# A change to a kernel

A Trainium2 kernel in Tile for eight cores. Each change is traced through the code before it is run; then its result is given, and at the end why.

## The inputs

From the reference program:

~~~python
kernel_name = 'mk_recurrent_d1_jaxref_r4_f74a61'
~~~

The reference program's inputs, by name, type and shape, before any split over the cores:

~~~text
L0_attn_x: bfloat16 [16, 512, 256]
L0_attn_W_down: bfloat16 [256, 128]
L0_attn_b_down: bfloat16 [128]
L0_attn_W_in: bfloat16 [128, 512]
L0_attn_conv_w: bfloat16 [256, 4]
L0_attn_conv_b: bfloat16 [256]
L0_attn_W_x: bfloat16 [256, 64]
L0_attn_W_dt: bfloat16 [32, 256]
L0_attn_b_dt: bfloat16 [256]
L0_attn_A_log: bfloat16 [256, 16]
L0_attn_D_skip: bfloat16 [256]
L0_attn_W_out: bfloat16 [256, 128]
L0_attn_ln_g: bfloat16 [128]
L0_attn_ln_b: bfloat16 [128]
L0_attn_W_up: bfloat16 [128, 256]
L0_attn_b_up: bfloat16 [256]
L0_ffn_gate: bfloat16 [256, 8]
L0_ffn_W1: bfloat16 [8, 256, 512]
L0_ffn_b1: bfloat16 [8, 512]
L0_ffn_W2: bfloat16 [8, 512, 256]
L0_ffn_b2: bfloat16 [8, 256]
~~~

## The kernel

This version passes the check below.

~~~python
from contextlib import ExitStack
from concourse import mybir, bass
from concourse.masks import make_identity
AF = mybir.ActivationFunctionType
Op = mybir.AluOpType
AX = mybir.AxisListType
BF = mybir.dt.bfloat16
F32 = mybir.dt.float32
ET = mybir.EngineType
D = 256
BD = 128
NST = 16
E = 8
H = 512
L = 512
NB = 2
T = NB * L
SEGS = ((0, 0, 512, 4, 512, 0), (1, 0, 384, 4, 384, 0), (1, 384, 128, 16, 130, 2))
UNITS = [(si, ng, d) for si, (_, _, _, gn, _, _) in enumerate(SEGS) for ng in range(NST // gn) for d in range(2)]
NU = len(UNITS)
CS = 0.25
FUNITS = [(0, (e,)) for e in range(E)] + [(1, (e,)) for e in range(E)] + [(2, (0, 1, 2, 3)), (2, (4, 5, 6, 7))]
DVE_BX = (0, 1)
ORDER = (
    "S< ST11 GC0 HP XT2p WPBa XT3p EC XT2v GA0 CV00p XT3v ST12 GT0 WXB GD0 CV01p CV00a WXD ST13 GB0 CV01a XP0p S> T< G3p0 XP0v G3v0 "
    "DT00p XD0 ST1a PB0 GW0 W.1 DT00a DT01p RS1 PB1 DT01a GP0 DX00 W.0 GP1 BX00 T> BL.0 SH1 GPa0 NM1 BX01 EX.0.0 XG.0 G0a EX.0.1 DX01 "
    "F1.0.0 GPa1 LL S.0a F1.0.1 R.0.0 XG.1 EX.0.2 F1.0.2 R.0.1 F1.0.3 BL.1 EX.0.3 BX02 XG.2 R.0.2 F1.1.0 BX.1 EX.1.0 F1.1.1 CL.0 R.0.3 "
    "F1.1.2 S.0 EX.1.1 F1.1.3 XG.3 R.1.0 F2.0 CL.1 EX.1.2 R.1.1 TWv EX.1.3 BX.2 BL.2 C.0 R.1.2 EX.2.0 F1.2.0 S.1 R.1.3 W.5 F1.2.1 "
    "EX.2.1 F1.2.2 W.3 R.2.0 F1.2.3 EX.2.2 W.4 F2.1 R.2.1 W.2 EX.2.3 LC R.2.2 W.6 EX.3.0 BX.3 W.7 Y.0 S.2 R.2.3 EX.3.1 G0b F1.3.0 "
    "EX.3.2 BNt R.3.0 EX.3.3 F1.3.1 BNe LG1 XG.4 BL.3 R.3.1 F1.3.2 C.1 LGa BNd R.3.2 F1.3.3 EX.4.0 GA1 CL.2 Y.1 R.3.3 BX.4 BNh EX.4.1 "
    "F2.2 S.3 GT1 EX.4.2 EX.4.3 EX.5.0 CV1p EX.5.1 XG.5 F1.4.0 EX.5.2 Z01p R.4.0 F1.4.1 EX.5.3 C.2 CV0p R.4.1 BX.5 A< F1.4.2 GB1 Y.2 "
    "R.4.2 C.3 CV0a Z00p CV1a F1.4.3 S.4 CL.3 Z01a Y.3 Z00a XG.7 R.4.3 F2.3 A> EX.6.0 BX.6 XPp EX.6.1 F1.5.0 XPv S.5 G3p1 R.5.0 XD1 "
    "F1.5.1 EX.6.2 DT0p F1.5.2 R.5.1 D< DT1p BL.4 XG.6 R.5.2 DT0a F1.5.3 DT1a F2.4 C.4 BX.7 R.5.3 D> DZ.8 DX C.5 Y.4 EX.6.3 G3v1 S.6 "
    "F1.6.0 CL.4 EX.7.0 Y.5 R.6.0 EX.7.1 GW1 TWg BL.5 F1.6.1 EX.7.2 F1.6.2 BX.8 R.6.1 TBp F1.6.3 TBv G1a R.6.2 F2.5 EX.7.3 DZ.9 C.6 "
    "R.6.3 G1b EX.8.0 BX.9 EX.8.1 F1.7.0 S.7 Y.6 EX.8.2 R.7.0 EX.8.3 F1.7.1 EX.9.0 F1.7.2 R.7.1 F1.7.3 XG.9 BL.6 EX.9.1 F2.6 R.7.2 "
    "EX.9.2 XG.8 DZ.10 S.8 R.7.3 EX.9.3 EX.10.0 BX.10 F1.8.0 EX.10.1 F1.8.1 R.8.0 F1.8.2 EX.10.2 F1.8.3 R.8.1 C.7 F2.7 EX.10.3 R.8.2 "
    "EX.11.0 K.8 CL.5 S.9 XG.11 R.8.3 G< Z11p Z10p F1.9.0 BX.11 Y.7 R.9.0 Z11a Z10a F1.9.1 YZ.0 GS.0 F1.9.2 F1.9.3 R.9.1 F2.8 K.9 C.8 "
    "XG.12 G> BL.7 C.9 R.9.2 BX.12 S.10 EX.11.1 O.0 CL.6 R.9.3 Y.8 SQ.0 Y.9 EX.11.2 EX.11.3 V.0 XG.10 EX.12.0 K.10 C.10 LN.0 S.11 Y.10 "
    "BX.13 EX.12.1 F1.10.0 EX.12.2 F1.10.1 R.10.0 EX.12.3 F1.10.2 R.10.1 F1.10.3 EX.13.0 F2.9 R.10.2 MC.0 XG.13 BL.8 EX.13.1 K.11 S.12 "
    "R.10.3 U.0 EX.13.2 F1.11.0 BX.14 UA.0 F1.11.1 R.11.0 F1.11.2 EX.13.3 F1.11.3 R.11.1 F2.10 EX.14.0 P.0 R.11.2 K.12 C.11 XG.14 "
    "EX.14.1 T.0 R.11.3 C.12 CL.7 EX.14.2 F1.12.0 EX.14.3 BX.15 S.13 Y.11 OB.0 F1.12.1 R.12.0 Y.12 EX.15.0 F1.12.2 R.12.1 EX.15.1 "
    "F1.12.3 BC.0 R.12.2 F2.11 DZ.16 K.13 EX.15.2 S.14 BX.16 R.12.3 EX.15.3 F1.13.0 EX.16.0 F1.13.1 R.13.0 F1.13.2 EX.16.1 F1.13.3 "
    "R.13.1 F2.12 C.13 EX.16.2 R.13.2 DZ.17 CL.8 K.14 EX.16.3 S.15 XG.15 Y.13 R.13.3 EX.16.4 F1.14.0 EX.16.5 F1.14.1 XG.16 F1.14.2 "
    "R.14.0 EX.16.6 F1.14.3 F2.13 R.14.1 C.14 EX.16.7 XG.17 K.15 R.14.2 C.15 EX.17.0 Y.14 S.16 R.14.3 F1.15.0 EX.17.1 BX.17 Y.15 R.15.0 "
    "ST.0 EX.17.2 F1.15.1 EX.17.3 F1.15.2 F1.15.3 R.15.1 F2.14 EX.17.4 R.15.2 EX.17.5 YZ.1 R.15.3 F1.16.0 EX.17.6 F1.16.1 C.16 R.16.0 "
    "O.1 EX.17.7 F1.16.2 SQ.1 S.17a Y.16 R.16.1 R.16.2 V.1 F1.16.3 LN.1 F2.15 C.17a R.16.3 MC.1 H< S.17 U.1 F1.17.0 UA.1 Y.17a R.17.0 "
    "F1.17.1 GS.1 C.17 F1.17.2 R.17.1 P.1 Y.17 H> T.1 YZ.2 O.2 OB.1 SQ.2 F1.17.3 BC.1 R.17.2 V.2 F2.16 LN.2 R.17.3 MC.2 I< U.2 F2.17 "
    "UA.2 GS.2 P.2 T.2 OB.2 BC.2 ST.1 ST.2 "
)
ESET = "natural_log_exp_and_others"
def input_shard_spec():
    return {"L0_attn_x": (("core_a", "core_b", "hbm"), None, None),
            "L0_ffn_W1": (("core_a", "core_b", "hbm"), None, None),
            "L0_ffn_b1": (("core_a", "core_b", "hbm"), None)}
def kernel(tc, ins, outs):
    nc = tc.nc
    v, s, g, pe, sy = nc.vector, nc.scalar, nc.gpsimd, nc.tensor, nc.sync
    ins = {k: a[tuple(slice(None) for _ in a.shape)] for k, a in ins.items()}
    out = outs[0][:, :, :]
    P = "L0_attn_"
    xbc_d = nc.dram_tensor("xbc_d", (NB, 32, L), BF)
    gt_d = nc.dram_tensor("gt_d", (NB, E, L), BF)
    with ExitStack() as es:
        cp = es.enter_context(tc.sbuf_pool(name="const", bufs=1))
        wk = es.enter_context(tc.sbuf_pool(name="work", bufs=2))
        pp = es.enter_context(tc.psum_pool(name="ps", bufs=1))
        es.enter_context(tc.manual_schedule(engines={ET.PE, ET.Activation, ET.DVE, ET.Pool, ET.SP}))
        def mm(dtype=F32, shape=(128, 512)):
            return pp.tile(list(shape), dtype, name="mm", tag="mm", bufs=4)
        def dep(a, b):
            tc.add_manual_dep(a.ins, b.ins.name, mybir.DependencyInfo(mybir.DependencyClass.Sync, mybir.DependencyReason.DATA), reason="order")
        x_sb = cp.tile([128, 8, D], BF, name="x_sb")
        xsrc = ins[P + "x"].rearrange("b (j p) d -> p (b j) d", p=128)
        w_in = cp.tile([128, 512], BF, name="w_in")
        gate = cp.tile([128, 2, E], BF, name="gate")
        convw = wk.tile([128, 256, 4], BF, name="convw", tag="yz", bufs=1)
        w_down = cp.tile([128, 2, BD], BF, name="w_down")
        vec = cp.tile([128, 11], BF, name="vec")
        w_x = cp.tile([128, 2, 64], BF, name="w_x")
        w_dt = cp.tile([32, 256], BF, name="w_dt")
        alog = cp.tile([128, 2, NST], BF, name="alog")
        w1 = [cp.tile([128, E, H], BF, name=f"w1_{i}") for i in range(2)]
        w1o = wk.tile([128, 2, H], BF, name="w1o", tag="xg", bufs=3)
        w2 = [cp.tile([128, 4, D], BF, name=f"w2_{e}") for e in range(E)]
        b1o = cp.tile([1, H], BF, name="b1o")
        b2r = cp.tile([8, D], BF, name="b2r")
        w_out = cp.tile([128, 2, BD], BF, name="w_out")
        w_up = cp.tile([128, D], BF, name="w_up")
        w2s = ins["L0_ffn_W2"].rearrange("e (k p) d -> p e k d", p=128)
        def ld(o, i):
            sy.dma_start(out=o, in_=i)
        def load_expert(e):
            ld(w2[e][:], w2s[:, e])
        es.enter_context(nc.allow_non_contiguous_dma(reason="per-partition vectors"))
        ld(x_sb[:, 0:2, :], xsrc[:, 0:2, :])
        s.dma_start(out=x_sb[:, 2:4, :], in_=xsrc[:, 2:4, :])
        ld(w1o[:], ins["L0_ffn_W1"].rearrange("e (k p) h -> p (e k) h", p=128))
        s.dma_start(out=x_sb[:, 4:6, :], in_=xsrc[:, 4:6, :])
        ld(b1o[:], ins["L0_ffn_b1"])
        ld(x_sb[:, 6:8, :], xsrc[:, 6:8, :])
        ld(alog[:], ins[P + "A_log"].rearrange("(k p) n -> p k n", p=128))
        ld(w_down[:], ins[P + "W_down"].rearrange("(k p) m -> p k m", p=128))
        ld(w_in[:], ins[P + "W_in"])
        ld(convw[:].rearrange("p d k -> p (d k)"), ins[P + "conv_w"].flatten().unsqueeze(0).to_broadcast([128, 1024]))
        ld(gate[:], ins["L0_ffn_gate"].rearrange("(k p) e -> p k e", p=128))
        ld(vec[:, 0:1], ins[P + "b_down"].unsqueeze(1))
        ld(vec[:, 1:3], ins[P + "conv_b"].rearrange("(k p) -> p k", p=128))
        ld(w_x[:], ins[P + "W_x"].rearrange("(k p) m -> p k m", p=128))
        ld(w_dt[:], ins[P + "W_dt"])
        ld(vec[:, 3:5], ins[P + "b_dt"].rearrange("(k p) -> p k", p=128))
        ld(b2r[:], ins["L0_ffn_b2"])
        def load_late():
            ld(vec[:, 5:7], ins[P + "D_skip"].rearrange("(k p) -> p k", p=128))
            ld(vec[:, 7:8], ins[P + "ln_g"].unsqueeze(1))
            ld(vec[:, 8:9], ins[P + "ln_b"].unsqueeze(1))
            ld(vec[:, 9:11], ins[P + "b_up"].rearrange("(k p) -> p k", p=128))
            ld(w_out[:], ins[P + "W_out"].rearrange("(k p) m -> p k m", p=128))
            ld(w_up[:], ins[P + "W_up"])
        ident = cp.tile([128, 128], BF, name="ident")
        make_identity(nc, ident[:])
        ones = cp.tile([128, 512], BF, name="ones")
        eps = cp.tile([128, 1], F32, name="eps")
        mhalf = cp.tile([128, 4], F32, name="mhalf")
        g.memset(mhalf[:], -0.5)
        hp = cp.tile([128, NB, 4 + L], BF, name="hp")
        inv128 = cp.tile([128, 128], BF, name="inv128")
        dA = [cp.tile([128, 2080], F32, name=f"dA{i}") for i in range(3)]
        v.memset(eps[:], 1e-5)
        v.memset(ones[:], 1.0)
        v.memset(hp[:, :, 0:4], 0.0)
        v.memset(inv128[:], 1.0 / BD)
        neg = cp.tile([128, 128], BF, name="neg")
        r64 = cp.tile([1, 128], BF, name="r64")
        v.memset(neg[:], -1.0 / D)
        v.memset(r64[:], 1.0 / (D * CS))
        ncs = cp.tile([128, 1], BF, name="ncs")
        v.memset(ncs[:], -CS)
        for t in dA:
            v.memset(t[:, 0:2048].rearrange("p (n t) -> p n t", n=4)[:, :, 0:1], 0.0)
        s.preload_act_table_set(ESET)
        def warm(n):
            w = mm()
            for _ in range(n):
                pe.matmul(w[:], lhsT=ones[:, 0:128], rhs=ones[:], start=True, stop=True)
        st = cp.tile([128, 8, 6], F32, name="st")
        mv = cp.tile([128, 8, 2], F32, name="mv")
        rstd = cp.tile([128, 8], F32, name="rstd")
        sd = cp.tile([128, 8], F32, name="sd")
        every = cp.tile([128, 8 * 4 * D], BF, name="every")
        xn = every[:, 0:8 * D].rearrange("p (j d) -> p j d", j=8)
        xnT = cp.tile([128, 2, T], BF, name="xnT")
        xT = every[:, 8 * D:8 * D + 2 * T].rearrange("p (k t) -> p k t", k=2)
        vecf = cp.tile([128, 11], F32, name="vecf")
        wk4 = cp.tile([128, 4, 256], BF, name="wk4")
        def transposes(src, j2):
            pt = mm(BF, (128, 2, 2, 128))
            for jj in range(2):
                for k in range(2):
                    pe.transpose(pt[:, k, jj, :], src[:, 2 * j2 + jj, 128 * k:128 * k + 128], ident[:])
            return pt
        def evac(eng, dst, j2, pt):
            o, i = dst[:, :, 256 * j2:256 * j2 + 256], pt[:].rearrange("p k j t -> p k (j t)")
            if eng is s:
                s.copy(o, i)
            else:
                v.tensor_copy(out=o, in_=i)
        def stats(*js):
            for j in js:
                v.bn_stats(out=st[:, j, :], in_=x_sb[:, j, :])
        def aggr(b):
            for j in range(4 * b, 4 * b + 4):
                v.bn_aggr(out=mv[:, j, :], in_=st[:, j, :])
        nb = cp.tile([128, 8], F32, name="nb")
        def shift(b):
            c = slice(4 * b, 4 * b + 4)
            v.scalar_tensor_tensor(out=nb[:, c], in0=mv[:, c, 0], scalar=-1.0, in1=rstd[:, c], op0=Op.mult, op1=Op.mult)
            v.tensor_scalar(out=nb[:, c], in0=nb[:, c], scalar1=CS, scalar2=None, op0=Op.add)
        def norm(eng, *js):
            for j in js:
                if eng is s:
                    s.activation(xn[:, j, :], x_sb[:, j, :], AF.Identity, bias=nb[:, j:j + 1], scale=rstd[:, j:j + 1])
                else:
                    eng.tensor_scalar(out=xn[:, j, :], in0=x_sb[:, j, :], scalar1=rstd[:, j:j + 1], scalar2=nb[:, j:j + 1],
                                      op0=Op.mult, op1=Op.add)
        w1p = wk.tile([128, 2, H], BF, name="w1p", tag="xg", bufs=3)
        w1ps = {}
        def w1_prep(i):
            w1ps[i] = pp.tile([128, L], F32, name="w1ps", tag=f"oacc{i}")
            p, c = w1ps[i][:].rearrange("p (k h) -> p k h", k=2), slice(256 * i, 256 * i + 256)
            pe.matmul(p, lhsT=ident[:], rhs=w1o[:, :, c], start=True, stop=False)
            for kk in range(2):
                pe.matmul(p, lhsT=neg[:], rhs=w1o[:, kk, c].unsqueeze(1).to_broadcast([128, 2, 256]), start=False, stop=False)
            pe.matmul(p, lhsT=r64[:], rhs=b1o[:, c].unsqueeze(1).to_broadcast([1, 2, 256]), start=False, stop=True)
        def w1_bcast(cc, i):
            cc.remote_dma_broadcast_einops(w1[i][:], w1p[:, i, :], remote_sem=cc.sems[i], repeat="R p f -> S p R f")
            cc.wait_inc(cc.sems[i], 16, acquire=[w1[i][:]])
        xc = cp.tile([128, 2, NB, L], BF, name="xc")
        zs = cp.tile([128, 2, NB, L], BF, name="zs")
        dt = cp.tile([128, 2, NB, L], BF, name="dt")
        dtx = cp.tile([128, 2, NB, L], BF, name="dtx")
        xd = cp.tile([64, NB, L], BF, name="xd")
        def down(b, eng):
            ph = mm()
            for k in range(2):
                pe.matmul(ph[:], lhsT=w_down[:, k, :], rhs=xnT[:, k, L * b:L * b + L], start=(k == 0), stop=(k == 1))
            if eng is s:
                s.activation(hp[:, b, 4:4 + L], ph[:], AF.Identity, bias=vecf[:, 0:1])
            else:
                v.tensor_scalar(out=hp[:, b, 4:4 + L], in0=ph[:], scalar1=vecf[:, 0:1], scalar2=None, op0=Op.add)
        def dtxmul(b, d):
            v.tensor_tensor(out=dtx[:, d, b, :], in0=dt[:, d, b, :], in1=xc[:, d, b, :], op=Op.mult)
        cs = cp.tile([128, E], F32, name="cs")
        lgt = cp.tile([128, 8, E], F32, name="lgt")
        lg1 = cp.tile([128, 4, E], F32, name="lg1")
        t8 = cp.tile([128, 8, E], F32, name="t8")
        u8 = cp.tile([128, 8, E], F32, name="u8")
        mx = cp.tile([128, 8, 8], F32, name="mx")
        sm = cp.tile([128, 8], F32, name="sm")
        s2 = cp.tile([128, 8], F32, name="s2")
        gb = cp.tile([128, NB, 4, E], BF, name="gb")
        gbc = [cp.tile([128, E, L], BF, name=f"gbc{b}") for b in range(NB)]
        gT = cp.tile([8, NB, L], BF, name="gT")
        sel8 = cp.tile([8, 2, 128], BF, name="sel8")
        sel = cp.tile([64, 4, 128], BF, name="sel")
        B8 = [128, 8, E]
        ps = {}
        def logits(b):
            ps["lg", b] = pp.tile([128, 5, E], F32, name="lg", tag="y0") if b == 0 else mm(F32, (128, 5, E))
            for j in range(4):
                for k in range(2):
                    pe.matmul(ps["lg", b][:, j, :], lhsT=xT[:, k, L * b + 128 * j:L * b + 128 * j + 128], rhs=gate[:, k, :],
                              start=(k == 0), stop=(k == 1))
            if b == 0:
                for k in range(2):
                    pe.matmul(ps["lg", b][:, 4, :], lhsT=ones[:, 0:128], rhs=gate[:, k, :], start=(k == 0), stop=(k == 1))
        def gate_logit(b):
            c, B4 = slice(4 * b, 4 * b + 4), [128, 4, E]
            if b == 0:
                v.tensor_copy(out=cs[:], in_=ps["lg", 0][:, 4, :])
            v.tensor_tensor(out=t8[:, c], in0=mv[:, c, 0:1].to_broadcast(B4), in1=cs[:].unsqueeze(1).to_broadcast(B4), op=Op.mult)
            v.tensor_tensor(out=lgt[:, c], in0=lg1[:] if b else ps["lg", 0][:, 0:4, :], in1=t8[:, c], op=Op.subtract)
            v.tensor_tensor(out=lgt[:, c], in0=lgt[:, c], in1=rstd[:, c].unsqueeze(2).to_broadcast(B4), op=Op.mult)
        def gate_max(b):
            c, B4 = slice(4 * b, 4 * b + 4), [128, 4, E]
            for j in range(4 * b, 4 * b + 4):
                v.max(out=mx[:, j, :], in_=lgt[:, j, :])
            v.tensor_tensor(out=t8[:, c], in0=lgt[:, c], in1=mx[:, c, 0:1].to_broadcast(B4), op=Op.subtract)
            v.tensor_tensor(out=lgt[:, c], in0=lgt[:, c], in1=mx[:, c, 1:2].to_broadcast(B4), op=Op.is_ge)
        def gate_tanh():
            s.activation(t8[:, 0:4], t8[:, 0:4], AF.Tanh, scale=0.5)
        def gate_untanh():
            f = lambda t: t[:, 0:4].rearrange("p a b -> p (a b)")
            v.tensor_scalar(out=u8[:, 0:4], in0=t8[:, 0:4], scalar1=-1.0, scalar2=1.0, op0=Op.mult, op1=Op.add)
            v.reciprocal(out=u8[:, 0:4], in_=u8[:, 0:4])
            v.scalar_tensor_tensor(out=f(t8), in0=f(t8), scalar=1.0, in1=f(u8), op0=Op.add, op1=Op.mult)
        def gate_norm(b):
            c, B4 = slice(4 * b, 4 * b + 4), [128, 4, E]
            v.reduce_sum(out=sm[:, c], in_=t8[:, c], axis=AX.X)
            v.tensor_tensor(out=t8[:, c], in0=t8[:, c], in1=lgt[:, c], op=Op.mult)
            v.reduce_sum(out=s2[:, c], in_=t8[:, c], axis=AX.X)
            v.scalar_tensor_tensor(out=sm[:, c], in0=sm[:, c], scalar=1e-12, in1=s2[:, c], op0=Op.mult, op1=Op.max)
            v.reciprocal(out=sm[:, c], in_=sm[:, c])
            v.tensor_tensor(out=gb[:, b], in0=t8[:, c], in1=sm[:, c].unsqueeze(2).to_broadcast(B4), op=Op.mult)
        def gate_turn(b):
            ps["gt", b] = mm(BF, (8, L))
            for j in range(4):
                pe.transpose(ps["gt", b][:, 128 * j:128 * j + 128], gb[:, b, j, :], ident[:])
        def gate_bc(b, e0, e1):
            ld(gbc[b][:, e0:e1], gt_d[b, e0:e1].unsqueeze(0).to_broadcast([128, e1 - e0, L]))
        Am = cp.tile([128, 2, NST], F32, name="Am")
        diagD = cp.tile([128, 2, 128], BF, name="diagD")
        carry = cp.tile([128, 2, NST], BF, name="carry")
        ypsum = {}
        bcs = {}
        bxs = {}
        hts = {}
        hcs = {}
        def geo(u):
            si, ng, d = UNITS[u]
            b, t0, n, gn, w, pad = SEGS[si]
            return si, ng, d, b, t0, n, gn, w, pad
        def view(t, u):
            _, _, _, _, _, n, gn, w, pad = geo(u)
            return t[:, 0:gn * w].rearrange("p (n t) -> p n t", n=gn)
        def bcload(si, ng, which, i0=0, i1=None):
            b, t0, n, gn, w, pad = SEGS[si]
            i1 = i1 or gn
            key = (si, ng, which)
            if key not in bcs:
                bcs[key] = wk.tile([128, 2048], BF, name="bt" if which == 0 else "ct")
            o = bcs[key][:, 0:gn * n].rearrange("p (n t) -> p n t", n=gn)[:, i0:i1]
            n0 = 16 * which + ng * gn
            ld(o, xbc_d[b, n0 + i0:n0 + i1, t0:t0 + n].unsqueeze(0).to_broadcast([128, i1 - i0, n]))
        def bcview(si, ng, which):
            b, t0, n, gn, w, pad = SEGS[si]
            return bcs[(si, ng, which)][:, 0:gn * n].rearrange("p (n t) -> p n t", n=gn)
        def dazero(u):
            _, _, _, _, _, n, gn, w, pad = geo(u)
            v.memset(view(dA[u % 3], u)[:, :, 0:max(pad, 1)], 0.0)
        def exps(u, i0=0, i1=None):
            si, ng, d, b, t0, n, gn, w, pad = geo(u)
            o = view(dA[u % 3], u)
            c0 = 0 if pad else 1
            for i in range(i0, i1 or gn):
                s.activation(o[:, i, pad + c0:pad + n], dt[:, d, b, t0 + c0:t0 + n], AF.Exp, scale=Am[:, d, ng * gn + i:ng * gn + i + 1])
        def bmul(u, eng, i0=0, i1=None):
            si, ng, d, b, t0, n, gn, w, pad = geo(u)
            i1 = i1 or gn
            if i0 == 0:
                bxs[u] = wk.tile([128, 2080], BF, name="bx", bufs=3)
            eng.tensor_tensor(out=view(bxs[u], u)[:, i0:i1, pad:pad + n],
                              in0=dtx[:, d, b, t0:t0 + n].unsqueeze(1).to_broadcast([128, i1 - i0, n]),
                              in1=bcview(si, ng, 0)[:, i0:i1], op=Op.mult)
        def scan(u, i0=0, i1=None):
            si, ng, d, b, t0, n, gn, w, pad = geo(u)
            i1 = i1 or gn
            if i0 == 0:
                hts[u] = wk.tile([128, 2080], BF, name="ht")
                if pad:
                    v.tensor_copy(out=view(bxs[u], u)[:, :, 0:pad], in_=carry[:, d, :].unsqueeze(2).to_broadcast([128, NST, pad]))
            f = lambda t: t[:, i0 * w:i1 * w]
            v.tensor_tensor_scan(out=f(hts[u]), data0=f(dA[u % 3]), data1=f(bxs[u]), initial=0.0, op0=Op.mult, op1=Op.add)
        def keep(u):
            si, ng, d, b, t0, n, gn, w, pad = geo(u)
            if si == 1:
                v.tensor_copy(out=carry[:, d, ng * gn:ng * gn + gn], in_=view(hts[u], u)[:, :, n - 1])
        def cmul(u, i0=0, i1=None):
            si, ng, d, b, t0, n, gn, w, pad = geo(u)
            i1 = i1 or gn
            if i0 == 0:
                hcs[u] = wk.tile([128, 2048], BF, name="hc", tag="hc", bufs=2)
            o = hcs[u][:, 0:gn * n].rearrange("p (n t) -> p n t", n=gn)
            v.tensor_tensor(out=o[:, i0:i1], in0=view(hts[u], u)[:, i0:i1, pad:pad + n], in1=bcview(si, ng, 1)[:, i0:i1], op=Op.mult)
        def ysum(u, i0=0, i1=None):
            si, ng, d, b, t0, n, gn, w, pad = geo(u)
            i1 = i1 or gn
            if t0 == 0 and ng == 0 and i0 == 0:
                ypsum[(b, d)] = pp.tile([128, L], F32, name=f"y{d}", tag=f"y{d}")
            yp = ypsum[(b, d)][:, t0:t0 + n]
            if ng == 0 and i0 == 0:
                pe.matmul(yp, lhsT=diagD[:, d, :], rhs=xc[:, d, b, t0:t0 + n], start=True, stop=False)
            hv = hcs[u][:, 0:gn * n].rearrange("p (n t) -> p n t", n=gn)
            for i in range(i0, i1):
                pe.matmul(yp, lhsT=ident[:], rhs=hv[:, i, :], start=False, stop=(ng * gn + i == NST - 1))
        oacc = {}
        xgs = {}
        hss = {}
        phs = {}
        def fgeo(f):
            si, ex = FUNITS[f]
            b, t0, n = SEGS[si][0:3]
            return b, t0, n, ex, len(ex)
        def xgate(f, eng):
            b, t0, n, ex, ne = fgeo(f)
            xgs[f] = wk.tile([128, 2 * L], BF, name="xg", bufs=3)
            if ne == 1:
                eng.tensor_tensor(out=xgs[f][:, 0:2 * n].rearrange("p (k t) -> p k t", k=2), in0=xnT[:, :, L * b + t0:L * b + t0 + n],
                                  in1=gbc[b][:, ex[0], t0:t0 + n].unsqueeze(1).to_broadcast([128, 2, n]), op=Op.mult)
            else:
                o = xgs[f][:, 0:2 * n * ne].rearrange("p (k e t) -> p k e t", k=2, e=ne)
                for k in range(2):
                    eng.tensor_tensor(out=o[:, k], in0=xnT[:, k, L * b + t0:L * b + t0 + n].unsqueeze(1).to_broadcast([128, ne, n]),
                                      in1=gbc[b][:, ex[0]:ex[0] + ne, t0:t0 + n], op=Op.mult)
        def ffn1(f, m):
            b, t0, n, ex, ne = fgeo(f)
            ph = phs[f, m] = mm()
            xv = xgs[f][:, 0:2 * n * ne].rearrange("p (k e t) -> p k e t", k=2, e=ne)
            for i, e in enumerate(ex):
                for k in range(2):
                    pe.matmul(ph[:, n * i:n * i + n], lhsT=w1[m // 2][:, e, 256 * k + 128 * (m % 2):256 * k + 128 * (m % 2) + 128], rhs=xv[:, k, i],
                              start=(k == 0), stop=(k == 1))
        def relu(f, m):
            b, t0, n, ex, ne = fgeo(f)
            if m == 0:
                hss[f] = wk.tile([128, 4, L], BF, name="hs", tag="hs", bufs=2)
            s.activation(hss[f][:, m, 0:n * ne], phs[f, m][:, 0:n * ne], AF.Relu)
        def ffn2(f):
            b, t0, n, ex, ne = fgeo(f)
            if ex[0] == 0:
                if t0 == 0:
                    oacc[b] = [pp.tile([128, L], F32, name=f"oacc{dh}", tag=f"oacc{dh}") for dh in range(2)]
                for dh in range(2):
                    pe.matmul(oacc[b][dh][:, t0:t0 + n], lhsT=b2r[:, 128 * dh:128 * dh + 128], rhs=gT[:, b, t0:t0 + n], start=True, stop=False)
            for i, e in enumerate(ex):
                for k in range(4):
                    for dh in range(2):
                        pe.matmul(oacc[b][dh][:, t0:t0 + n], lhsT=w2[e][:, k, 128 * dh:128 * dh + 128], rhs=hss[f][:, k, n * i:n * i + n],
                                  start=False, stop=(e == E - 1 and k == 3))
        wo_c = cp.tile([128, 2, BD], BF, name="wo_c")
        wom = cp.tile([128, 2], F32, name="wom")
        wup_g = cp.tile([128, D], BF, name="wup_g")
        biasT = cp.tile([128, 2], F32, name="biasT")
        def tw_g():
            g.tensor_scalar(out=wup_g[:], in0=w_up[:], scalar1=vecf[:, 7:8], scalar2=None, op0=Op.mult)
        def tw_v():
            v.reduce_sum(out=wom[:], in_=w_out[:], axis=AX.X)
            v.tensor_scalar(out=wom[:], in0=wom[:], scalar1=1.0 / BD, scalar2=None, op0=Op.mult)
            for k in range(2):
                v.tensor_scalar(out=wo_c[:, k], in0=w_out[:, k], scalar1=wom[:, k:k + 1], scalar2=None, op0=Op.subtract)
        def tb_p():
            ps["tb"] = mm(F32, (128, 2))
            for dh in range(2):
                pe.matmul(ps["tb"][:, dh:dh + 1], lhsT=w_up[:, 128 * dh:128 * dh + 128], rhs=vec[:, 8:9], start=True, stop=True)
        def tb_a():
            for dh in range(2):
                s.activation(biasT[:, dh:dh + 1], ps["tb"][:, dh:dh + 1], AF.Identity, bias=vecf[:, 9 + dh:10 + dh])
        gsT = [cp.tile([128, 2, L], BF, name=f"gsT{b}") for b in range(1)] * 2
        tl = {0: {}, 1: {}, 2: {}}
        def gsilu(si):
            b, t0, n = SEGS[si][0:3]
            for dh in range(2):
                s.activation(gsT[b][:, dh, t0:t0 + n], oacc[b][dh][:, t0:t0 + n], AF.Silu)
        def fin_yz(si):
            b, t0, n = SEGS[si][0:3]
            yz = tl[si]["yz"] = wk.tile([128, 2, L], BF, name="yz", tag="yz", bufs=1)
            for d in range(2):
                v.tensor_tensor(out=yz[:, d, 0:n], in0=ypsum[(b, d)][:, t0:t0 + n], in1=zs[:, d, b, t0:t0 + n], op=Op.mult)
        def fin_out(si):
            n, t = SEGS[si][2], tl[si]
            t["pm"] = mm()
            for d in range(2):
                pe.matmul(t["pm"][:, 0:n], lhsT=wo_c[:, d, :], rhs=t["yz"][:, d, 0:n], start=(d == 0), stop=(d == 1))
        def fin_sq(si):
            n, t = SEGS[si][2], tl[si]
            t["mc"] = wk.tile([128, L], BF, name="mc", bufs=1)
            t["sq"] = wk.tile([128, L], BF, name="sq", bufs=1)
            s.activation(t["sq"][:, 0:n], t["pm"][:, 0:n], AF.Square)
            s.copy(t["mc"][:, 0:n], t["pm"][:, 0:n])
        def fin_var(si):
            n, t = SEGS[si][2], tl[si]
            t["pv"] = mm()
            pe.matmul(t["pv"][:, 0:n], lhsT=inv128[:], rhs=t["sq"][:, 0:n], start=True, stop=True)
        def fin_ln(si):
            n, t = SEGS[si][2], tl[si]
            rs = t["rs"] = wk.tile([128, L], F32, name="rs", bufs=1)
            s.activation(rs[:, 0:n], t["pv"][:, 0:n], AF.Ln, bias=eps[:])
            s.activation(rs[:, 0:n], rs[:, 0:n], AF.Exp, scale=-0.5)
        def fin_mc(si):
            n, t = SEGS[si][2], tl[si]
            t["mcn"] = wk.tile([128, L], BF, name="mcn", bufs=1)
            v.tensor_tensor(out=t["mcn"][:, 0:n], in0=t["mc"][:, 0:n], in1=t["rs"][:, 0:n], op=Op.mult)
        def fin_u(si):
            n, t = SEGS[si][2], tl[si]
            t["pu"] = [mm() for _ in range(2)]
            for dh in range(2):
                pe.matmul(t["pu"][dh][:, 0:n], lhsT=wup_g[:, 128 * dh:128 * dh + 128], rhs=t["mcn"][:, 0:n], start=True, stop=True)
        def fin_ua(si):
            n, t = SEGS[si][2], tl[si]
            t["ub"] = wk.tile([128, 2, L], BF, name="ub", bufs=1)
            for dh in range(2):
                s.activation(t["ub"][:, dh, 0:n], t["pu"][dh][:, 0:n], AF.Identity, bias=biasT[:, dh:dh + 1])
        def fin_p(si):
            (b, t0, n), t = SEGS[si][0:3], tl[si]
            t["pr"] = wk.tile([128, 2, L], BF, name="pr", bufs=1)
            for dh in range(2):
                v.tensor_tensor(out=t["pr"][:, dh, 0:n], in0=t["ub"][:, dh, 0:n], in1=gsT[b][:, dh, t0:t0 + n], op=Op.mult)
        def fin_tok(si):
            (b, t0, n), t = SEGS[si][0:3], tl[si]
            nj = n // 128
            t["po"] = []
            for j0 in range(0, nj, 2):
                jn = min(2, nj - j0)
                po = mm(F32, (128, 2, D))
                t["po"].append((po, j0, jn))
                for j in range(j0, j0 + jn):
                    for dh in range(2):
                        c = slice(128 * dh, 128 * dh + 128)
                        pe.matmul(po[:, j - j0, c], lhsT=ident[:], rhs=x_sb[:, 4 * b + t0 // 128 + j, c], start=True, stop=False)
                        pe.matmul(po[:, j - j0, c], lhsT=t["pr"][:, dh, 128 * j:128 * j + 128], rhs=ident[:],
                                  start=False, stop=True)
        def fin_ob(si):
            t = tl[si]
            t["ob"] = wk.tile([128, 4, D], BF, name="ob", bufs=1)
            for po, j0, jn in t["po"]:
                s.copy(t["ob"][:, j0:j0 + jn, :], po[:, 0:jn, :])
        def ev_view(si):
            b, t0, n = SEGS[si][0:3]
            f = n // 128 * D
            o = 8 * (t0 // 128 * D)
            return every[:, o:o + 8 * f].rearrange("p (r f) -> p r f", r=8), f
        def exchange(cc, recv, si):
            ev, f = ev_view(si)
            cc.remote_dma_broadcast_einops(ev, tl[si]["ob"][:].rearrange("p j d -> p (j d)")[:, 0:f], remote_sem=recv, repeat="R p f -> S p R f")
            cc.wait_inc(recv, 16, acquire=[ev])
        def store(si):
            b, t0, n = SEGS[si][0:3]
            ev, f = ev_view(si)
            dst = out.rearrange("(r b) t d -> b r t d", b=NB)[b][:, t0:t0 + n, :].rearrange("r (j p) d -> p r j d", p=128)
            if n == 128:
                ld(dst[:, :, 0, :], ev)
            else:
                for r in range(8):
                    ld(dst[:, r], ev[:, r, :].rearrange("p (j d) -> p j d", d=D))
        def rstd_of(b):
            c = slice(4 * b, 4 * b + 4)
            s.activation(sd[:, c], mv[:, c, 1], AF.Ln, bias=eps[:])
            s.activation(rstd[:, c], sd[:, c], AF.Exp, scale=-0.5)
        warm(4)
        stats(0, 1)
        pts = [transposes(x_sb, 0)]
        stats(2, 3)
        pts.append(transposes(x_sb, 1))
        w1_prep(0)
        aggr(0)
        rstd_of(0)
        stats(4)
        shift(0)
        evac(s, xT, 0, pts[0])
        norm(v, 0)
        norm(s, 1)
        norm(v, 2)
        norm(g, 3)
        v.tensor_copy(out=w1p[:, 0, :], in_=w1ps[0][:])
        pcs = pp.tile([128, 1], F32, name="pcs", tag="y1")
        for k in range(2):
            pe.matmul(pcs[:], lhsT=w_down[:, k, :], rhs=ncs[:], start=(k == 0), stop=(k == 1))
        ptn = [transposes(xn, 0), transposes(xn, 1)]
        evac(s, xT, 1, pts[1])
        evac(s, xnT, 0, ptn[0])
        evac(v, xnT, 1, ptn[1])
        v.tensor_tensor(out=vecf[:, 0:1], in0=vec[:, 0:1], in1=pcs[:], op=Op.add)
        s.activation(Am[:], alog[:], AF.Exp)
        cw4 = convw[:].rearrange("p d k -> p k d")
        def taps(d):
            c = slice(128 * d, 128 * d + 128)
            g.tensor_tensor(out=wk4[:, :, c], in0=w_in[:, c].unsqueeze(1).to_broadcast([128, 4, 128]), in1=cw4[:, :, c], op=Op.mult)
        def early_consts():
            g.tensor_scalar(out=Am[:], in0=Am[:], scalar1=-1.0, scalar2=None, op0=Op.mult)
            g.tensor_copy(out=sel[:], in_=ident[0:64, 32:36].unsqueeze(2).to_broadcast([64, 4, 128]))
            g.tensor_copy(out=sel8[:], in_=ident[0:8, 0:2].unsqueeze(2).to_broadcast([8, 2, 128]))
        PAIRS = [(0, k) for k in range(4)] + [(1, k) for k in range(4)] + [(2, 0)]
        SILU, SOFT = "silu_and_others", "softplus"
        def ps_conv(b, d):
            ps["cv", b, d] = mm()
            for k in range(4):
                pe.matmul(ps["cv", b, d][:], lhsT=wk4[:, k, 128 * d:128 * d + 128], rhs=hp[:, b, 1 + k:1 + k + L], start=(k == 0), stop=(k == 3))
        def a_conv(b, d):
            s.activation(xc[:, d, b, :], ps["cv", b, d][:], AF.Silu, bias=vecf[:, 1 + d:2 + d])
        def ps_z(b, d):
            ps["z", b, d] = mm()
            pe.matmul(ps["z", b, d][:], lhsT=w_in[:, 256 + 128 * d:384 + 128 * d], rhs=hp[:, b, 4:4 + L], start=True, stop=True)
        def ps_x(b):
            ps["x", b] = mm(F32, (64, 512))
            for d in range(2):
                pe.matmul(ps["x", b][:], lhsT=w_x[:, d, :], rhs=xc[:, d, b, :], start=(d == 0), stop=(d == 1))
        def ps_dt(b, d):
            ps["dt", b, d] = mm()
            pe.matmul(ps["dt", b, d][:], lhsT=w_dt[:, 128 * d:128 * d + 128], rhs=xd[0:32, b, :], start=True, stop=True)
        def a_dt(b, d):
            s.activation(dt[:, d, b, :], ps["dt", b, d][:], AF.Softplus, bias=vecf[:, 3 + d:4 + d])
        def ps_dn(b):
            ps["dn", b] = mm()
            for k in range(2):
                pe.matmul(ps["dn", b][:], lhsT=w_down[:, k, :], rhs=xnT[:, k, L * b:L * b + L], start=(k == 0), stop=(k == 1))
        def x_turn(j2):
            ps["xt", j2] = transposes(x_sb, j2)
        def bc_row(i):
            ps["pb", i] = pp.tile([128, L], F32, name="pb", tag=f"y{i}")
            pe.matmul(ps["pb", i][:], lhsT=sel[:, i, :], rhs=xd[:, 0, :], start=True, stop=True)
        def bx0(i):
            if i == 0:
                bxs[0] = wk.tile([128, 2080], BF, name="bx", bufs=3)
            v.tensor_tensor(out=bxs[0][:, 512 * i:512 * i + 512], in0=dtx[:, 0, 0, :], in1=ps["pb", i][:], op=Op.mult)
        def gate_row(e):
            ps["gp", e] = mm()
            pe.matmul(ps["gp", e][:], lhsT=sel8[:, e, :], rhs=gT[:, 0, :], start=True, stop=True)
        def late_consts():
            g.tensor_copy(out=vecf[:, 5:11], in_=vec[:, 5:11])
            for k in range(2):
                g.tensor_scalar(out=diagD[:, k], in0=ident[:], scalar1=vecf[:, 5 + k:6 + k], scalar2=None, op0=Op.mult)
        TK = {
            "LC": late_consts, "LL": load_late, "TWg": tw_g, "TWv": tw_v, "TBp": tb_p, "TBv": tb_a,
            "XD0": lambda: ld(xbc_d[0], xd[32:64, 0, :]), "XP0p": lambda: ps_x(0), "XP0v": lambda: v.tensor_copy(out=xd[:, 0, :], in_=ps["x", 0][:]),
            "HP": lambda: v.tensor_scalar(out=hp[:, 0, 4:4 + L], in0=ps["dn", 0][:], scalar1=vecf[:, 0:1], scalar2=None, op0=Op.add),
            "S<": lambda: s.preload_act_table_set(SILU), "S>": lambda: None, "T<": lambda: s.preload_act_table_set(SOFT), "T>": lambda: s.preload_act_table_set(ESET),
            "EC": early_consts, "WXD": lambda: None, "WPBa": lambda: s.copy(w1p[:, 1, :], w1ps[1][:]),
            "ST1a": lambda: [aggr(1), v.tensor_scalar(out=sd[:, 4:8], in0=mv[:, 4:8, 1], scalar1=1e-5, scalar2=None, op0=Op.add)],
            "RS1": lambda: g.tensor_tensor(out=rstd[:, 4:8], in0=sd[:, 4:8], in1=mhalf[:], op=Op.pow),
            "SH1": lambda: shift(1), "NM1": lambda: norm(g, 4, 5, 6, 7),
            "LGa": lambda: s.copy(lg1[:], ps["lg", 1][:, 0:4, :]), "GT0": gate_tanh, "GD0": gate_untanh, "GT1": lambda: s.activation(t8[:, 4:8], t8[:, 4:8], AF.Exp),
            "G3v0": lambda: v.tensor_copy(out=gT[:, 0, :], in_=ps["gt", 0][:]), "G3v1": lambda: s.copy(gT[:, 1, :], ps["gt", 1][:]),
            "GPa0": lambda: v.tensor_copy(out=gbc[0][:, 0, :], in_=ps["gp", 0][:]), "GPa1": lambda: s.copy(gbc[0][:, 1, :], ps["gp", 1][:]),
            "G0a": lambda: gate_bc(0, 2, 4), "G0b": lambda: gate_bc(0, 4, 8),
            "BX02": lambda: bmul(0, v if 0 in DVE_BX else g, 2, 4), "S.0a": lambda: scan(0, 0, 2), "S.0": lambda: scan(0, 2, 4),
            "G1a": lambda: gate_bc(1, 0, 4), "G1b": lambda: gate_bc(1, 4, 8),
            "BNt": lambda: ps.update(bn=[transposes(xn, 2), transposes(xn, 3)]),
            "BNe": lambda: [evac(s, xnT, 2 + i, ps["bn"][i]) for i in range(2)],
            "BNd": lambda: ps_dn(1), "BNh": lambda: s.activation(hp[:, 1, 4:4 + L], ps["dn", 1][:], AF.Identity, bias=vecf[:, 0:1]),
            "A<": lambda: s.preload_act_table_set(SILU), "A>": lambda: s.preload_act_table_set(ESET),
            "D<": lambda: s.preload_act_table_set(SOFT), "D>": lambda: s.preload_act_table_set(ESET),
            "G<": lambda: s.preload_act_table_set(SILU), "G>": lambda: s.preload_act_table_set(ESET),
            "H<": lambda: s.preload_act_table_set(SILU), "H>": lambda: s.preload_act_table_set(ESET),
            "I<": lambda: s.preload_act_table_set(SILU),
            "XPp": lambda: ps_x(1), "XPv": lambda: s.copy(xd[:, 1, :], ps["x", 1][:]), "XD1": lambda: ld(xbc_d[1], xd[32:64, 1, :]),
            "DX": lambda: [dtxmul(1, d) for d in range(2)],
            "S.17a": lambda: scan(17, 0, 8), "S.17": lambda: scan(17, 8, 16),
            "C.17a": lambda: cmul(17, 0, 8), "C.17": lambda: cmul(17, 8, 16),
            "Y.17a": lambda: ysum(17, 0, 8), "Y.17": lambda: ysum(17, 8, 16),
        }
        for d in range(2):
            for b, q in ((0, "0"), (1, "")):
                TK[f"CV{q}{d}p"] = lambda b=b, d=d: ps_conv(b, d)
                TK[f"CV{q}{d}a"] = lambda b=b, d=d: a_conv(b, d)
                TK[f"DT{q}{d}p"] = lambda b=b, d=d: ps_dt(b, d)
                TK[f"DT{q}{d}a"] = lambda b=b, d=d: a_dt(b, d)
            TK[f"DX0{d}"] = lambda d=d: dtxmul(0, d)
            TK[f"XT{2 + d}p"] = lambda d=d: x_turn(2 + d)
            TK[f"XT{2 + d}v"] = lambda d=d: evac(s, xT, 2 + d, ps["xt", 2 + d])
            TK[f"PB{d}"] = lambda d=d: bc_row(d)
            TK[f"BX0{d}"] = lambda d=d: bx0(d)
            TK[f"GP{d}"] = lambda d=d: gate_row(d)
            TK["LGp" if d == 0 else "LG1"] = lambda d=d: logits(d)
            TK[f"GC{d}"] = lambda d=d: gate_logit(d)
            TK[f"GA{d}"] = (lambda: gate_max(0)) if d == 0 else (lambda: [gate_logit(1), gate_max(1)])
            TK[f"GB{d}"] = lambda d=d: gate_norm(d)
            TK[f"G3p{d}"] = lambda d=d: gate_turn(d)
            TK[f"GW{d}"] = lambda d=d: ld(gt_d[d], gT[:, d, :])
            for b in range(2):
                TK[f"Z{b}{d}p"] = lambda b=b, d=d: ps_z(b, d)
                TK[f"Z{b}{d}a"] = lambda b=b, d=d: s.activation(zs[:, d, b, :], ps["z", b, d][:], AF.Silu)
        for j in (1, 2, 3):
            TK[f"ST1{j}"] = lambda j=j: stats(4 + j)
        GEN = {
            "W": load_expert, "BL": lambda p: bcload(*PAIRS[p], 0), "CL": lambda p: bcload(*PAIRS[p], 1),
            "XG": lambda f: xgate(f, g if f else v), "F1": ffn1, "R": relu, "F2": ffn2, "S": scan, "C": cmul, "Y": ysum, "K": keep, "DZ": dazero,
            "EX": lambda u, c: exps(u, *((c, c + 1) if u < 16 else (2 * c, 2 * c + 2))),
            "BX": lambda u: bmul(u, v if u in DVE_BX else g),
            "YZ": fin_yz, "O": fin_out, "SQ": fin_sq, "V": fin_var, "LN": fin_ln, "MC": fin_mc, "U": fin_u, "UA": fin_ua, "P": fin_p,
            "T": fin_tok, "OB": fin_ob, "GS": gsilu, "ST": store,
        }
        def go(names):
            for n in names:
                if n in TK:
                    TK[n]()
                else:
                    k, *a = n.split(".")
                    GEN[k](*map(int, a))
        order = ORDER.split()
        i0, i1, i2 = (order.index(f"BC.{si}") for si in range(3))
        iw = order.index("WXB")
        with tc.collective(replica_groups=[list(range(8))], shared_outs=[w1[0][:], w1[1][:]], sems=2) as cc:
            taps(0)
            w1_bcast(cc, 0)
            g.tensor_copy(out=vecf[:, 1:5], in_=vec[:, 1:5])
            taps(1)
            logits(0)
            ps_dn(0)
            w1_prep(1)
            go(order[:iw])
            w1_bcast(cc, 1)
        go(order[iw + 1:i0])
        with tc.collective(replica_groups=[list(range(8))], shared_outs=[every[:]], sems=1) as cc:
            exchange(cc, cc.sems[0], 0)
        go(order[i0 + 1:i1])
        with tc.collective(replica_groups=[list(range(8))], shared_outs=[every[:]], sems=2) as cc:
            exchange(cc, cc.sems[0], 1)
            go(order[i1 + 1:i2])
            exchange(cc, cc.sems[1], 2)
            go(order[i2 + 1:])
~~~

## The check

Each version is built for the chip and then run in the instruction-level simulator with its race detector on. The run must end, and the outputs must be finite and agree with the reference within bounds. A version can fail by a data race, a semaphore race, a deadlock, NaN or inf, wrong values, a read of memory that it has not written, or a refusal by the build. The simulator fills memory that was never written with NaN and refuses most reads of bytes that still belong to an earlier tile. Tile gives a tile its slot at its first write; tiles of one tag take their slots in the order in which the code first writes them, while other ready work may be reordered; a deadlock over slots is found when the kernel is built.

## Change 1, to the kernel above

~~~diff
--- before.py
+++ after.py
@@ -1,6 +1,7 @@
 from contextlib import ExitStack
 from concourse import mybir, bass
 from concourse.masks import make_identity
+from concourse.replica_groups import get_cc_xor_peer_info
 AF = mybir.ActivationFunctionType
 Op = mybir.AluOpType
 AX = mybir.AxisListType
@@ -480,8 +481,14 @@
             return every[:, o:o + 8 * f].rearrange("p (r f) -> p r f", r=8), f
         def exchange(cc, recv, si):
             ev, f = ev_view(si)
-            cc.remote_dma_broadcast_einops(ev, tl[si]["ob"][:].rearrange("p j d -> p (j d)")[:, 0:f], remote_sem=recv, repeat="R p f -> S p R f")
-            cc.wait_inc(recv, 16, acquire=[ev])
+            src = tl[si]["ob"][:].rearrange("p j d -> p (j d)")[:, 0:f]
+            for arm in tc.SwitchCoreId([ET.Pool], n=128):
+                r = arm.logical % 8
+                to = [get_cc_xor_peer_info(arm.logical - r + q, q, node_id_4=arm.node_id_4) for q in range(8)]
+                cc.remote_dma(ev[:, r], src, remote_sem=recv, pid=to[r].peer_pid, routing_id=to[r].peer_routing_id,
+                              dma_engine_mask=to[r].peer_dma_mask)
+                if r == 0:
+                    cc.wait_inc(recv, sum(bin(t.peer_dma_mask).count("1") for t in to), acquire=[ev])
         def store(si):
             b, t0, n = SEGS[si][0:3]
             ev, f = ev_view(si)
~~~

### Trace

1. The diff in order.
   - Hunk one imports `get_cc_xor_peer_info`, a host-side helper.
   - Hunk two replaces the broadcast in `exchange` by a Pool switch over core ids. Each arm issues one `remote_dma` of `src` (`ob`, columns 0 to f) into `ev[:, r]` at one peer. The arm with `r == 0` alone holds `wait_inc(recv, ...)`. It touches `every`, `ob`, `cc.sems[0]` and `cc.sems[1]`; no tag, shape or PSUM bank changes.

2. Who is the destination? `to[q]` is built for core `arm.logical - r + q` with xor distance `q`. With base B = `arm.logical - r`, a multiple of 8, core B+q xor q is B. For r=0 the target is B itself; for r=3, `to[3]` is (B+3) xor 3 = B; for r=7, (B+7) xor 7 = B. So all eight cores send to core B, and no core sends to B+1 through B+7. The removed call had `repeat="R p f -> S p R f"`, which filled the R axis on every core.

3. Does core B receive its slots once each? Sender r writes `ev[:, r]`, so slots 0 to 7 are disjoint. For si=0, f = 4*256 = 1024 and 8*f = 8192, the whole of `every`. For si=1, f = 768 over columns 0 to 6144; for si=2, f = 256 over 6144 to 8192. No overlap between the last two and no access out of bounds.

4. Is the wait count on core B right? It sums the set bits of all eight masks, and sender q uses `to[q].peer_dma_mask`. The Trainium skill states that each participating engine's last descriptor makes a strongly ordered increment, so the total matches one increment per engine per sender. The mask width is not printed, but the sum follows the masks actually passed. Nothing printed breaks the count, and `acquire=[ev]` sits behind it.

5. Can a late write to core B meet an earlier store there? `ST.0` stands before `BC.1`, and the third collective opens with `shared_outs=[every[:]]`, which declares `every` to the peers. The si=2 exchange uses `sems[1]` and columns the si=1 exchange leaves alone. The readiness protocol itself is not printed; no race is shown.

6. Is `ob` overwritten during a send? It has `bufs=1`, and `OB.1` rewrites it after `BC.0`. Each arm names `src` as the DMA's source, so Tile tracks that read and places the wait. This closes without needing the receive wait on cores 1 to 7.

7. What does `store` read on cores B+1 to B+7? `go` runs `ST.0`, `ST.1` and `ST.2` with no core test, and `store(0)` runs `for r in range(8): ld(dst[:, r], ev[:, r, :]...)`. The writers of `every` there are only `xn` (columns 0 to 2048) and `xT` (2048 to 4096, since 8*256 + 2*1024 = 4096). Slot r covers 1024r to 1024r+1024, so slots 0 to 3 hold normalised input and its transpose. Slots 4 to 7, columns 4096 to 8192, have no writer on those cores.

8. Does a later store repair this? `store(1)` reads columns 0 to 6144 with f=768: slot 5 spans 3840 to 4608 and slot 7 spans 5376 to 6144, again unwritten beyond 4096. `store(2)` reads 6144 to 8192, wholly unwritten. Together they cover both batch halves, so on seven cores `out` receives unwritten bytes for the upper ranks and stale finite data for the lower ones.

9. Does the missing wait itself matter on those cores? No remote write arrives there, and no wait hangs. The consequence traced here lies in content. By the check's description, unwritten memory reads as NaN, and that NaN goes straight by DMA into `out`.

10. Whether the outputs of all eight cores are compared is not printed. `outs[0]` is stored in full by every core, and no output sharding appears. If only core B's output counted, steps 3 to 5 would support a pass, the riskiest access being the eight remote writes closed by the summed `wait_inc`. If all count, NaN in `out` comes ahead of the wrong finite values in slots 0 to 3, and it is certain on every schedule. The forecast is NaN in the outputs of cores 1 to 7, with real doubt from the unseen comparison.

Verdict before the run: it produces NaN or inf (chance of passing: 40 in 100).

### Result

The version read memory that it had not written, or went out of bounds.

~~~text
concourse.bass_interp.WorkerFailure: Worker process crashed during simulation: 2 (exit code 1), 5 (exit code 1), 7 (exit code 1), 8 (exit code 1)
Worker 2 raised RuntimeError: Attempt to read data for sbuf tensor every_178 (id: 46) accessed memory that's uninitialized
(The other workers' errors are in this exception's `raised`, and on stderr.)
~~~

## Trying a fix

Steps 2 and 7 found this: worker 2's uninitialized read of `every_178` is likely `store(0)`'s, since `to[r]` names only core B. The other workers' errors are cut off. Each arm must send its slot to all eight peers and announce its own eight arrivals.

~~~diff
--- before.py
+++ after.py
@@ -485,9 +485,10 @@
             for arm in tc.SwitchCoreId([ET.Pool], n=128):
                 r = arm.logical % 8
-                to = [get_cc_xor_peer_info(arm.logical - r + q, q, node_id_4=arm.node_id_4) for q in range(8)]
-                cc.remote_dma(ev[:, r], src, remote_sem=recv, pid=to[r].peer_pid, routing_id=to[r].peer_routing_id,
-                              dma_engine_mask=to[r].peer_dma_mask)
-                if r == 0:
-                    cc.wait_inc(recv, sum(bin(t.peer_dma_mask).count("1") for t in to), acquire=[ev])
+                to = [get_cc_xor_peer_info(arm.logical, q, node_id_4=arm.node_id_4) for q in range(8)]
+                by = [get_cc_xor_peer_info(arm.logical - r + (r ^ q), q, node_id_4=arm.node_id_4) for q in range(8)]
+                for t in to:
+                    cc.remote_dma(ev[:, r], src, remote_sem=recv, pid=t.peer_pid, routing_id=t.peer_routing_id,
+                                  dma_engine_mask=t.peer_dma_mask)
+                cc.wait_inc(recv, sum(bin(t.peer_dma_mask).count("1") for t in by), acquire=[ev])
         def store(si):
             b, t0, n = SEGS[si][0:3]
~~~

For a fixed core, q from 0 to 7 names every peer once, so each receiver gets slots 0 to 7, and the stores after the join wait for the announced count. The new risk is that count: it assumes one increment per mask bit, which the first run did not prove on core B. The helper's masks and the build's handling of eight sends per arm are also unprinted. A pass is likelier than not. Chance of passing: 74 in 100.

The patched version passed the check.

The run confirms that with all eight peers served no unwritten read remains, and that the summed mask bits arrive with no race reported; the patched version was not run on a chip. It does not test `to` and `by` apart, nor show which cores' outputs are compared. The patch cures the fault and keeps `remote_dma` in all three exchanges. It gives up the single destination: eight sends per arm, and an announced count on every core.

## Why change 1 failed

The deciding rule is that the simulator refuses most reads of unwritten bytes, these stores' among them; it comes from the check text and the message. Before the change, the broadcast's `repeat="R p f -> S p R f"` filled the R axis on every core, and `wait_inc(recv, 16, acquire=[ev])` made each store wait for it. After the change every `remote_dma` goes to the first core of the group of eight, so on the other seven the upper columns of `every` have no writer when the stores read them. A chip would likely copy whatever bytes lay there into `out` on seven cores; whether anyone uses those outputs is not printed, so harm is unclear (not run).

The trace in hindsight. The forecast missed the outcome, though steps 2 and 7 found the cause. Step 9 is false in "that NaN goes straight by DMA into `out`": the simulator refused the read first. Step 10 is false in "If only core B's output counted, steps 3 to 5 would support a pass": the read fails on other cores whatever is compared. Its "NaN in `out` comes ahead" repeats step 9, and so does step 8's "on seven cores `out` receives unwritten bytes". Step 7's "normalised input and its transpose" is wrong in a detail: `xT` is copied from transposes of `x_sb`, so it holds the transpose of the raw input. Step 8 is false in "Together they cover both batch halves": segments 1 and 2 both have b=1, and b=0 belongs to `store(0)`. Its split into unwritten upper ranks and stale lower ranks fails for `store(2)`, whose columns 6144 to 8192 have no local writer for any rank; step 10's "wrong finite values in slots 0 to 3" has the same limit. Step 6 stands, and step 5 left the readiness protocol open. The failing run tests neither; for step 6, the patched version sends by `remote_dma` in all three exchanges, with `OB.1` and `OB.2` rewriting `ob` after earlier sends, and it passed with the race detector on. The stale finite data that steps 7 and 8 name would have been a second fault wherever those outputs are compared; the patched version overwrites those slots too, so its pass leaves open which outputs are compared.

To carry over. When a broadcast becomes sends to one core, check every unconditional reader of the destination on the cores that no longer receive, and list which columns of that tile were written earlier, by a local writer or by an earlier arrival; in the simulator most reads of unwritten bytes, these stores' among them, stop the run before any output is compared, and columns written earlier in the same tile would be read as stale data instead.
